# A change to a kernel

A Trainium2 kernel in raw Bass. Each change is traced through the code before it is run; then its result is given, and at the end why.

## The inputs

From the reference program:

~~~python
kernel_name = 'mk_adj_ffn_d2_adj_r2_713ed9'
~~~

The reference program's inputs, by name, type and shape:

~~~text
x: float32 [2048, 128]
adj: int32 [2048, 2048]
L0_gnn_W_gcn: float32 [127, 127]
L0_gnn_W_att: float32 [128, 128]
L0_gnn_a_att: float32 [256, 1]
L0_ffn_weight: float32 [128, 128]
L0_ffn_bias: float32 [128]
L1_gnn_W: float32 [128, 128]
L1_gnn_a: float32 [256, 1]
L1_ffn_Wq_pk: float32 [128, 1024]
L1_ffn_pk_keys: float32 [2, 128, 8, 64]
L1_ffn_Wq: float32 [128, 1024]
L1_ffn_keys_table: float32 [131072, 128]
L1_ffn_values_table: float32 [131072, 128]
L1_ffn_Wo: float32 [1024, 128]
~~~

## The kernel

This version passes the check below. Parts that the changes do not touch are left out, as marked.

~~~python
from contextlib import ExitStack
import concourse.bass as bass
from concourse import mybir
F32 = mybir.dt.float32
BF16 = mybir.dt.bfloat16
I32 = mybir.dt.int32
U32 = mybir.dt.uint32
ALU = mybir.AluOpType
ACT = mybir.ActivationFunctionType
X = mybir.AxisListType.X
P = 128
N = 2048
T = N // P
D = 128
G = 4
GT = T // G
GC = N // G
HEADS = 8
NKEY = 128
TOPK = 16
DK = D // 2
NKV = NKEY * NKEY
QSCALE = float(D) ** -0.5
LN_EPS = 1e-5
MASK_FILL = -9e15
CAUSAL_FILL = -1e30
LOWEST = -3.0e38
ARC_MIN = 1.0 + 1e-7
ARC_ROOT = 4.8828128e-4
NORM2_MIN = 1e-30
MIN_NORM = 1e-15
LNS_EPS = 1e-8
ALPHA = 0.2
RING = 4
QUARTERS = 4
QK = TOPK // QUARTERS
AHEAD = 4
ROWS = 2 * RING
ROW_SLOTS = (3, 6)
OUT_BANKS = ((0, 1, 5, 6), (1, 5, 6))
TURN_BANKS = (2, 3, 4)
GROUPS = [(0, 2), (2, 6), (6, 10), (10, 14), (14, 16)]
GROUP_AT = {21: 0, 47: 1, 62: 2}
QUERY_AT = {22: 0, 33: 1, 48: 2, 57: 3}
SIM_AT = {23: 0, 34: 1, 49: 2, 58: 3}
ELU_AT = {12: 0, 43: 1, 59: 2}
NORM_AT = {17: 0, 44: 1, 60: 2}
ROWS_AT = {21: 0, 47: 1, 62: 2}
BEST_AT = {36: 0, 44: 1, 60: 2}
LATE = {8, 10, 11, 14}
EARLY_ELU_AT = {28: 0, 44: 1, 60: 2}
WIDE_BANKS = (1, 2, 3, 0)
ROW_BANKS = (4, 5, 0, 1)
STAIRS = [(0, 1, 16), (1, 1, 8), (2, 2, 5), (4, 4, 3), (8, 8, 1)]
NCAND = sum(n * w for _, n, w in STAIRS)
class Count:
    def __init__(self):
        self.n = 0
    def one(self):
        self.n += 1
        return 1
def build(nc, x_d, adj_d, wg_d, watt_d, aatt_d, wffn_d, bffn_d, wgat_d, agat_d, wpkq_d, pkk_d, table_d, wo_d, out_d):
    with ExitStack() as ctx:
        def sb(name, shape, dt=F32):
            return ctx.enter_context(nc.sbuf_tensor(name, shape, dt))
        def sem(name):
            return ctx.enter_context(nc.semaphore(name))
        ps = ctx.enter_context(nc.psum_tensor("ps", [P, 8, 512], F32))
# ... lines 69 to 71 left out
        ring = sb("ring", [P, RING, TOPK, 2 * D])
# ... lines 73 to 89 left out
        def prow_of(layer, t):
            s = t % ROW_SLOTS[layer]
            return prow[:, s, :] if s < 3 else stagedf[:, s - 3, :]
# ... lines 93 to 95 left out
        ident = sb("ident", [P, P])
# ... lines 97 to 120 left out
        wpkq = sb("wpkq", [P, 2 * D])
        keyd = sb("keyd", [P, 2 * NKEY])
        wo = sb("wo", [P, D])
# ... lines 124 to 127 left out
        pos = sb("pos", [P, 2, TOPK], U32)
        half = sb("half", [P, 2, 2, TOPK])
        cand = sb("cand", [P, 2, NCAND])
        candr = sb("candr", [P, NCAND])
        best = sb("best", [P, 2, TOPK])
        bpos = sb("bpos", [P, TOPK], U32)
        bposf = sb("bposf", [P, TOPK])
        pick = sb("pick", [P, TOPK, NCAND])
        rowf = sb("rowf", [P, TOPK])
        rows = sb("rows", [P, ROWS, TOPK], U32)
        nbest = sb("nbest", [P, 2])
        wexp = sb("wexp", [P, 2, TOPK])
        wsum = sb("wsum", [P, 2])
        wrec = sb("wrec", [P, 2])
        wgt = sb("wgt", [P, 4, TOPK])
        hoff = sb("hoff", [P, 1])
        fin = sb("fin", [P, 4, D])
        kv_ps, end_ps = ps[:, 1, 2 * D:4 * D], ps[:, 0, 0:2 * D]
        iota_ps = ps[:, 0, 2 * D:2 * D + NCAND]
        cand_ps = ps[:, 0, 2 * D + NCAND:2 * D + 2 * NCAND]
        ident_ps = ps[:, 0, 3 * D:4 * D]
        def diag(t):
            return stagedf[:, 1 + t % 2, :].rearrange("p (k n) -> p k n", k=TOPK)
# ... lines 151 to 165 left out
        rows_ready, tr_full, tr_sb = sem("rows_ready"), sem("tr_full"), sem("tr_sb")
        prep_sb = sem("prep_sb")
        abs_ready, sgn_full, sgn_sb = sem("abs_ready"), sem("sgn_full"), sem("sgn_sb")
        t_ready, wide_full, s2w_ok = sem("t_ready"), sem("wide_full"), sem("s2w_ok")
        p_ready, p_used, pt_full, pt_sb = sem("p_ready"), sem("p_used"), sem("pt_full"), sem("pt_sb")
        hp_full, hp_free, sums_ok = sem("hp_full"), sem("hp_free"), sem("sums_ok")
        h_full, h_sb, s2_full, s2_sb = sem("h_full"), sem("h_sb"), sem("s2_full"), sem("s2_sb")
        bank7_free, act_ln = sem("bank7_free"), sem("act_ln")
        head_in, head_used, wo_in, wo_used = sem("head_in"), sem("head_used"), sem("wo_in"), sem("wo_used")
        qp_full, qp_sb, sim_full, sim_sb, sim_free = sem("qp_full"), sem("qp_sb"), sem("sim_full"), sem("sim_sb"), sem("sim_free")
        best_ready, wexp_ready, rows_full = sem("best_ready"), sem("wexp_ready"), sem("rows_full")
        gathered = [[sem(f"gathered{i}_{q}") for q in range(QUARTERS)] for i in range(RING)]
        slot_free, last_in = sem("slot_free"), sem("last_in")
        diag_ready, sum_full = sem("diag_ready"), sem("sum_full")
        kv_full, kt_full, kt_sb = sem("kv_full"), sem("kt_full"), sem("kt_sb")
        s_full, nmax_full, prob_full = sem("s_full"), sem("nmax_full"), sem("prob_full")
        ot_full, ot_sb, proj_full, bank1_free = sem("ot_full"), sem("ot_sb"), sem("proj_full"), sem("bank1_free")
        out_ready, out_done = sem("out_ready"), sem("out_done")
        block = ctx.enter_context(nc.Block())
        @block.sync
        def _(sp):
            x_t = x_d.rearrange("(t p) d -> p t d", p=P)
            for g in range(G):
                sp.dma_start(xs[:, g * GT:(g + 1) * GT, :], x_t[:, g * GT:(g + 1) * GT, :]).then_inc(in_x[g], 16)
            sp.wait_ge(in_fold, 16 * 4)
            sp.wait_ge(in_w, 16 * 3)
            for t in range(T):
                if t >= 3:
                    sp.wait_ge(staged_free, t - 2)
                sp.dma_start(staged[:, t % 3, :], adj_d[t * P:(t + 1) * P, :]).then_inc(in_adj[t % 3], 16)
            def load_head(h):
                sp.dma_start(wpkq[:, :], wpkq_d[h]).then_inc(head_in, 16)
                sp.dma_start(keyd[0:DK, 0:NKEY], pkk_d[h, 0:DK, :]).then_inc(head_in, 16)
                sp.dma_start(keyd[DK:2 * DK, NKEY:2 * NKEY], pkk_d[h, DK:2 * DK, :]).then_inc(head_in, 16)
            sp.wait_ge(const_ok, 1)
            load_head(0)
            sp.dma_start(wo[:, :], wo_d[0]).then_inc(wo_in, 16)
            with sp.Fori(1, HEADS) as h:
                sp.wait_ge(head_used, 1)
                sp.sem_inc(head_used, -1)
                load_head(h)
                sp.wait_ge(wo_used, 1)
                sp.sem_inc(wo_used, -1)
                sp.dma_start(wo[:, :], wo_d[h]).then_inc(wo_in, 16)
            sp.wait_ge(out_ready, 1)
            o = out_d.rearrange("(t p) d -> p t d", p=P)
            sp.dma_start(o[:, 0:T - 3, :], xs[:, 0:T - 3, :]).then_inc(out_done, 16)
            sp.wait_ge(out_ready, 2)
            sp.dma_start(o[:, T - 3:T, :], xs[:, T - 3:T, :]).then_inc(out_done, 16)
            sp.wait_ge(out_done, 32)
        @block.gpsimd
        def _(pool):
            nc.gpsimd.memset(wg, 0.0).then_inc(wg_zero, 1)
            nc.gpsimd.memset(keyd[:, :], 0.0).then_inc(const_pool, 1)
            nc.gpsimd.memset(ident[:, :], 0.0).then_inc(const_pool, 1)
            nc.gpsimd.memset(causal[:, :], 0.0).then_inc(const_pool, 1)
            nc.gpsimd.memset(hoff[:, :], 0.0).then_inc(const_pool, 1)
            pool.wait_ge(const_pool, 4)
            nc.gpsimd.affine_select(out=ident[:, :], in_=ident[:, :], compare_op=ALU.not_equal, fill=1.0,
                                    base=0, pattern=[[-1, P]], channel_multiplier=1).then_inc(const_pool, 1)
            nc.gpsimd.affine_select(out=causal[:, :], in_=causal[:, :], compare_op=ALU.is_ge, fill=CAUSAL_FILL,
                                    base=0, pattern=[[-1, P]], channel_multiplier=1).then_inc(const_pool, 1)
            nc.gpsimd.iota(iota[:, :], pattern=[[1, NCAND]], base=0, channel_multiplier=0,
                           allow_small_or_imprecise_dtypes=True).then_inc(const_pool, 1)
            pool.wait_ge(const_pool, 7)
            pool.sem_inc(const_ok, 1)
            for g in range(G):
                pool.wait_ge(norm_ok, G + g + 1)
                part = xs[:, g * GT:(g + 1) * GT, :]
                nc.gpsimd.tensor_tensor(part, part, bffn[:, :].unsqueeze(1).to_broadcast([P, GT, D]), ALU.add).then_inc(bias_ok, 1)
            def gather(t):
                pool.wait_ge(rows_full, 1)
                pool.sem_inc(rows_full, -1)
                pool.wait_ge(slot_free, 1)
                pool.sem_inc(slot_free, -1)
                for k in range(TOPK):
                    nc.gpsimd.indirect_dma_start(
                        ring[:, t % RING, k, :], None, table_d,
                        bass.IndirectOffsetOnAxis(ap=rows[:, t % ROWS, k:k + 1], axis=0),
                    ).then_inc(last_in if t == T - 1 and k == TOPK - 1 else gathered[t % RING][k // QK], 16)
            with pool.Fori(0, HEADS):
                for t in range(T):
                    gather(t)
        @block.vector
        def _(dve):
            v = nc.vector
            c = Count()
            S = [sc[:, i, :] for i in range(24)]
            def bc(a, w):
                return a.unsqueeze(2).to_broadcast([P, T, w])
            def ask():
                dve.wait_ge(from_act, 1)
                dve.sem_inc(from_act, -1)
            def moments(lo, hi):
                for t in range(lo, hi):
                    v.bn_stats(stats[:, t, :], xs[:, t, :]).then_inc(dve_done, c.one())
# ... lines 262 to 368 left out
            def masked(layer, t):
                col = slice(t, t + 1)
                if layer == 0:
                    dve.wait_ge(in_adj[t % 3], 16 * (t // 3 + 1))
                    v.tensor_scalar(maskb[:, t, :], staged[:, t % 3, :], 0.0, MASK_FILL, ALU.is_le, ALU.mult).then_inc(dve_done, c.one())
                    dve.wait_ge(dve_done, c.n)
                    dve.sem_inc(staged_free, 1)
                    if t >= ROW_SLOTS[0]:
                        dve.wait_ge(p_used, 1)
                        dve.sem_inc(p_used, -1)
                    v.tensor_tensor_reduce(prow_of(0, t), s2b[:, :], maskb[:, t, :], 1.0, LOWEST,
                                           ALU.add, ALU.max, mrow[:, t:t + 1]).then_inc(dve_done, c.one())
                    dve.wait_ge(dve_done, c.n)
                    v.tensor_tensor(mq[:, col], mrow[:, col], s1[:, col], ALU.add).then_inc(dve_done, c.one())
                    dve.wait_ge(dve_done, c.n)
                    v.tensor_tensor(nb[:, col], s1[:, col], mq[:, col], ALU.subtract).then_inc(t_ready, 1)
                    return
                if t == 0:
                    lifted(0)
                at = c.n
                if t + 1 < T:
                    lifted(t + 1)
                dve.wait_ge(dve_done, at)
                row = prow_of(1, t)
                v.tensor_tensor_reduce(row, row, maskb[:, t, :], 1.0, LOWEST,
                                       ALU.add, ALU.max, mrow[:, col]).then_inc(dve_done, c.one())
                dve.wait_ge(dve_done, c.n)
                v.tensor_scalar(nb[:, col], mrow[:, col], -1.0, None, ALU.mult).then_inc(t_ready, 1)
                if t % RING == RING - 1:
                    dve.sem_inc(slot_free, 1)
# ... lines 399 to 412 left out
            def rows_done(layer):
                dve.wait_ge(p_used, ROW_SLOTS[layer])
                dve.sem_inc(p_used, -ROW_SLOTS[layer])
            def early_elu_in(g):
                cols = slice(g * GC, (g + 1) * GC)
                v.tensor_scalar(hT[:, cols], uf[:, cols], 0.0, None, ALU.min).then_inc(to_act, 1)
# ... lines 419 to 439 left out
            def elu_in(g):
                lo, hi = GROUPS[g]
                part = u[:, lo:hi, :]
                dve.wait_ge(sums_ok, hi)
                v.reciprocal(rinv[:, lo:hi], rsum[:, lo:hi]).then_inc(dve_done, c.one())
                dve.wait_ge(dve_done, c.n)
                v.tensor_tensor(part, part, rinv[:, lo:hi].unsqueeze(2).to_broadcast([P, hi - lo, D]), ALU.mult).then_inc(dve_done, c.one())
                dve.wait_ge(dve_done, c.n)
                v.tensor_scalar(fin[:, 0:hi - lo, :], part, 0.0, None, ALU.min).then_inc(to_act, 1)
            def elu_out(g):
                lo, hi = GROUPS[g]
                part = fin[:, 0:hi - lo, :]
                ask()
                v.scalar_tensor_tensor(part, part, -1.0, u[:, lo:hi, :], ALU.add, ALU.max).then_inc(dve_done, c.one())
                dve.wait_ge(dve_done, c.n)
                v.tensor_tensor(xs[:, lo:hi, :], xs[:, lo:hi, :], part, ALU.add).then_inc(dve_done, c.one())
                dve.wait_ge(dve_done, c.n)
                for t in range(lo, hi):
                    v.bn_stats(stats[:, t, :], xs[:, t, :]).then_inc(dve_done, c.one())
                dve.wait_ge(dve_done, c.n)
                for t in range(lo, hi):
                    v.bn_aggr(mv[:, t, :], stats[:, t, :]).then_inc(dve_done, c.one())
                dve.wait_ge(dve_done, c.n)
                v.tensor_scalar(S[0][:, lo:hi], mv[:, lo:hi, 1], LN_EPS, None, ALU.add).then_inc(to_act, 1)
            def normal(g):
                lo, hi = GROUPS[g]
                var, tmp, r = S[0][:, lo:hi], S[1][:, lo:hi], S[2][:, lo:hi]
                ask()
                v.tensor_tensor(tmp, var, r, ALU.mult).then_inc(dve_done, c.one())
                dve.wait_ge(dve_done, c.n)
                v.tensor_tensor(tmp, tmp, r, ALU.mult).then_inc(dve_done, c.one())
                dve.wait_ge(dve_done, c.n)
                v.tensor_scalar(tmp, tmp, -0.5, 1.5, ALU.mult, ALU.add).then_inc(dve_done, c.one())
                dve.wait_ge(dve_done, c.n)
                v.tensor_tensor(r, r, tmp, ALU.mult).then_inc(dve_done, c.one())
                dve.wait_ge(dve_done, c.n)
                v.scalar_tensor_tensor(S[3][:, lo:hi], mv[:, lo:hi, 0], -1.0, r, ALU.mult, ALU.mult).then_inc(to_act, 1)
# ... lines 477 to 557 left out
            def settle():
                dve.wait_ge(dve_done, c.n)
# ... lines 560 to 572 left out
            def find_second(t):
                for p in range(2):
                    v.max(half[:, p, 0, 8:16], simr[:, p, :])
# ... lines 576 to 596 left out
            def find_best_second(t):
                v.max(best[:, t % 2, 8:16], candr[:, :]).then_inc(best_ready, 1)
            def find_best_index(t):
                v.tensor_copy(bposf[:, 0:8], bpos[:, 0:8])
                v.max_index(bpos[:, 8:16], best[:, t % 2, 8:16], candr[:, :])
            def look_up_1(t):
                v.tensor_copy(bposf[:, 8:16], bpos[:, 8:16])
            def look_up_2(t):
                v.tensor_tensor(pick[:, :, :], bposf[:, :].unsqueeze(2).to_broadcast([P, TOPK, NCAND]),
                                iota_ps.unsqueeze(1).to_broadcast([P, TOPK, NCAND]), ALU.is_equal)
            def look_up_3(t):
                v.tensor_tensor(pick[:, :, :], pick[:, :, :],
                                cand_ps.unsqueeze(1).to_broadcast([P, TOPK, NCAND]), ALU.mult)
            def look_up_4(t):
                v.tensor_reduce(rowf[:, :], pick[:, :, :], X, ALU.add)
            def look_up_5(t):
                v.tensor_copy(rows[:, t % ROWS, :], rowf[:, :]).then_inc(rows_full, 1)
            def weigh_1(t):
                dve.wait_ge(wexp_ready, 1)
                dve.sem_inc(wexp_ready, -1)
                v.reciprocal(wrec[:, t % 2:t % 2 + 1], wsum[:, t % 2:t % 2 + 1])
            def weigh_2(t):
                v.tensor_scalar(wgt[:, t % 4, :], wexp[:, t % 2, :], wrec[:, t % 2:t % 2 + 1], None, ALU.mult)
            def spread(t):
                v.tensor_tensor(diag(t), ident_ps.unsqueeze(1).to_broadcast([P, TOPK, P]),
                                wgt[:, t % 4, :].unsqueeze(2).to_broadcast([P, TOPK, P]), ALU.mult).then_inc(diag_ready, 1)
            def score_max(t):
                dve.wait_ge(s_full, 1)
# ... lines 625 to 637 left out
            def find_halves(t):
                find_start(t)
                if t == 0:
                    v.tensor_copy(iota_ps, iota[:, :])
                    v.tensor_copy(ident_ps, ident[:, :])
                v.drain()
                for f in (find_replace, find_second, find_index):
                    f(t)
                    v.drain()
            def find_all(t):
                for f in (find_rows, find_pairs, find_best, find_best_replace, find_best_second,
                          find_best_index, look_up_1, look_up_2, look_up_3, look_up_4):
                    f(t)
                    v.drain()
                look_up_5(t)
            def step(t, first, last):
                a = (t + AHEAD) % T
                begun = not (first and t == 0)
                find = begun and not (last and t >= T - AHEAD)
                out = not (first and t < 2)
                weigh = begun and not (last and t >= T - AHEAD + 1)
                if t == T - AHEAD and find:
                    v.tensor_scalar(hoff[:, :], hoff[:, :], float(NKV), None, ALU.add)
                if find:
                    find_start(a)
                if out:
                    add_out_1((t - 2) % T)
                v.drain()
                if find:
                    find_replace(a)
                if out:
                    add_out_2((t - 2) % T)
                v.drain()
                if find:
                    find_second(a)
                if begun:
                    score_max((t - 1) % T)
                if not (last and t == T - 1):
                    spread((t + 1) % T)
                v.drain()
                if find:
                    find_index(a)
                if weigh:
                    weigh_1((t + AHEAD - 1) % T)
                v.drain()
                if weigh:
                    weigh_2((t + AHEAD - 1) % T)
                if find:
                    find_all(a)
                if last and t == T - 1:
                    v.drain()
                    dve.sem_inc(out_ready, 1)
            def weigh(t):
                weigh_1(t)
                v.drain()
                weigh_2(t)
            dve.sem_inc(sim_free, 1)
# ... lines 695 to 703 left out
            elu_out(0)
            masked(1, 6)
            normal(0)
            masked(1, 7)
            masked(1, 8)
            find_halves(0)
            find_all(0)
            masked(1, 9)
            masked(1, 10)
            find_halves(1)
            find_all(1)
            weigh(0)
            elu_in(1)
            masked(1, 11)
            elu_out(1)
            masked(1, 12)
            normal(1)
            masked(1, 13)
            masked(1, 14)
            find_halves(2)
            find_all(2)
            weigh(1)
            elu_in(2)
            masked(1, 15)
            elu_out(2)
            find_halves(3)
            normal(2)
            elu_in(3)
            find_all(3)
            dve.wait_ge(p_used, 1)
            dve.sem_inc(p_used, -1)
            spread(0)
            weigh(2)
            find_halves(4)
            elu_out(3)
            find_all(4)
            normal(3)
            elu_in(4)
            elu_out(4)
            normal(4)
            dve.wait_ge(p_used, ROW_SLOTS[1] - 1)
            dve.sem_inc(p_used, -(ROW_SLOTS[1] - 1))
            weigh(AHEAD - 1)
            v.drain()
            for t in range(T):
# ... lines 749 to 770 left out
        def _(act):
            s = nc.scalar
            S = [sc[:, i, :] for i in range(24)]
# ... lines 774 to 781 left out
            act.dma_start(bffn[64:P, :], bffn_d.partition_broadcast(64)).then_inc(in_w, 16)
            def answer(out, in_, func, scale=1.0):
                act.wait_ge(to_act, 1)
                act.sem_inc(to_act, -1)
                s.activation(out, in_, func, scale=scale).then_inc(from_act, 1)
            def turned(reader):
                for g in range(G):
                    act.wait_ge(tr_full, 1)
                    act.sem_inc(tr_full, -1)
                    s.activation(aT[:, g * GC:(g + 1) * GC], ps[:, g, :], ACT.Copy).then_inc(reader, 1)
            def after_ln(out, ln, scale):
                act.wait_ge(act_ln, 1)
                act.sem_inc(act_ln, -1)
                return s.activation(out, ln, ACT.Exp, scale=scale)
# ... lines 796 to 808 left out
            def sinh_parts(x):
# ... lines 810 to 815 left out
                s.activation(S[18], S[17], ACT.Exp)
                s.activation(S[19], S[17], ACT.Exp, scale=-1.0).then_inc(from_act, 1)
            def turned(g):
                act.wait_ge(tr_full, 1)
                act.sem_inc(tr_full, -1)
                s.activation(aT[:, g * GC:(g + 1) * GC], ps[:, g, :], ACT.Copy).then_inc(tr_sb, 1)
            def squares(g, of, out, to):
                for i in range(GT):
                    t = g * GT + i
# ... lines 825 to 827 left out
            act.wait_ge(fold_full, 1)
            s.activation(fold[:, 0, :], ps[:, 4, 0:P], ACT.Copy).then_inc(fold_sb, 1)
            norm_roots()
            act.wait_ge(fold_full, 2)
            s.activation(wga, ps[:, 5, 0:P], ACT.Copy)
            s.activation(work[:, 2 * N + D:2 * N + 3 * D], ps[:, 5, P:3 * P], ACT.Copy).then_inc(fold_sb, 1)
            for g in range(G):
                turned(g)
                if g == 0:
                    act.wait_ge(fold_full, 3)
                    s.activation(w12[:, :, :].rearrange("p l k -> p (l k)"), ps[:, 6, 0:4], ACT.Copy).then_inc(fold_sb, 1)
                act.wait_ge(norm_ok, g + 1)
                squares(g, lambda t: xn[:, t, 1:D], S[3], u)
# ... lines 841 to 861 left out
            def attend(layer):
                def turned_probs(n):
                    act.wait_ge(pt_full, 1)
                    act.sem_inc(pt_full, -1)
                    s.activation(ptg[:, n % 3, :], ps[:, TURN_BANKS[n % 3], :], ACT.Copy).then_inc(pt_sb, 1)
                def probs(t):
                    row = prow_of(layer, t)
# ... lines 869 to 910 left out
            def summed(t):
                act.wait_ge(hp_full, 1)
                act.sem_inc(hp_full, -1)
                s.activation(u[:, t, :], ps[:, OUT_BANKS[1][t % len(OUT_BANKS[1])], 0:D], ACT.Copy).then_inc(sums_ok, 1)
            def rows_in(g):
                lo, hi = GROUPS[g]
# ... lines 917 to 927 left out
            def group_out(g):
                lo, hi = GROUPS[g]
                act.wait_ge(tr_full, 1)
                act.sem_inc(tr_full, -1)
                s.activation(aT[:, lo * P:hi * P], ps[:, 7, 0:(hi - lo) * P], ACT.Copy).then_inc(bank7_free, 1)
            def query_out():
                act.wait_ge(qp_full, 1)
                act.sem_inc(qp_full, -1)
                s.activation(qpk[:, :], ps[:, 7, 0:P], ACT.Copy).then_inc(qp_sb, 1)
            def sim_out(t):
                act.wait_ge(sim_full, 1)
                act.sem_inc(sim_full, -1)
                s.activation(sim[:, t % 2, :], ps[:, 7, 2 * P:4 * P], ACT.Copy).then_inc(sim_sb, 1)
                s.activation(qT[:, t % 8, :], ps[:, 7, P:2 * P], ACT.Copy, scale=QSCALE).then_inc(bank7_free, 1)
            def exp_best(t):
                act.wait_ge(best_ready, 1)
                act.sem_inc(best_ready, -1)
                s.activation(wexp[:, t % 2, :], best[:, t % 2, :], ACT.Exp, bias=nbest[:, t % 2:t % 2 + 1],
                             accum_out=wsum[:, t % 2:t % 2 + 1]).then_inc(wexp_ready, 1)
            def kv_out(t, of=kv_ps):
                act.wait_ge(sum_full, 1)
                act.sem_inc(sum_full, -1)
                act.sem_inc(slot_free, 1)
                s.activation(kv[:, t, :], of, ACT.Copy).then_inc(kv_full, 1)
            attend(0)
            for g in range(G):
# ... lines 954 to 983 left out
            for w in range(G):
                act.wait_ge(wide_full, G + w + 1)
                s.activation(s2w[:, w * GC:(w + 1) * GC], s2b[:, w * GC:(w + 1) * GC], ACT.Copy, scale=ALPHA).then_inc(s2w_ok, 1)
            for g in range(G):
                act.wait_ge(h_full, 1)
                act.sem_inc(h_full, -1)
                s.activation(hBf[:, g * GC:(g + 1) * GC], ps[:, ROW_BANKS[g], :], ACT.Copy).then_inc(h_sb, 1)
            attend(1)
            query_out()
# ... lines 993 to 999 left out
            def project_out(t):
                act.wait_ge(qp_full, 1)
                act.sem_inc(qp_full, -1)
                s.activation(qpk[:, :], ps[:, 2, 0:P], ACT.Copy)
                s.activation(qT[:, t % 8, :], ps[:, 2, P:2 * P], ACT.Copy, scale=QSCALE).then_inc(qp_sb, 1)
                act.wait_ge(sim_full, 1)
                act.sem_inc(sim_full, -1)
                if t == T - 1:
                    act.sem_inc(head_used, 1)
                s.activation(sim[:, t % 2, :], ps[:, 3, 0:2 * P], ACT.Copy).then_inc(sim_sb, 1)
            def softmax(t):
                act.wait_ge(nmax_full, 1)
                act.sem_inc(nmax_full, -1)
                L = (t + 1) * P
                s.activation(prob[:, t % 2, 0:L], ps[:, 4:8, :].rearrange("p b n -> p (b n)")[:, 0:L], ACT.Exp,
                             bias=nmax[:, t % 2:t % 2 + 1], accum_out=psum_row[:, t % 4:t % 4 + 1]).then_inc(prob_full, 1)
            def turned_out(t, parity, key=None):
                for b in range(t // 4 + 1):
                    if key and b == 2:
                        kv_out(key, end_ps)
                        key_out(key)
                    n = min(4, t + 1 - 4 * b)
                    act.wait_ge(pt_full, 1)
                    act.sem_inc(pt_full, -1)
                    s.activation(pts[:, (parity + b) % 2, 0:n * P], ps[:, 2 + (parity + b) % 2, 0:n * P],
                                 ACT.Copy).then_inc(pt_sb, 1)
                act.wait_ge(ot_full, 1)
                act.sem_inc(ot_full, -1)
                s.activation(oT[:, :], ps[:, 1, 0:P], ACT.Copy).then_inc(ot_sb, 1)
            def key_out(t):
                act.wait_ge(kt_full, 1)
                act.sem_inc(kt_full, -1)
                s.activation(kT[:, t * P:(t + 1) * P], ps[:, 2, 0:P], ACT.Copy).then_inc(kt_sb, 1)
            def step(t, first, last):
                if not (last and t >= T - AHEAD + 1):
                    exp_best((t + AHEAD - 1) % T)
                if not (last and t >= T - AHEAD - 1):
                    project_out((t + AHEAD + 1) % T)
                if last and t == T - 1:
                    softmax(t - 1)
                    turned_out(t - 1, PARITY[t - 1], t)
                    return
                if first and t == 0:
                    key_out(0)
                    return
                softmax((t - 1) % T)
                if t > 0:
                    kv_out(t)
                turned_out((t - 1) % T, PARITY[(t - 1) % T])
                if t == 0:
                    kv_out(0)
                key_out(t)
            for t in range(T):
                step(t, True, False)
            with act.Fori(1, HEADS - 1):
                for t in range(T):
                    step(t, False, False)
            for t in range(T):
                step(t, False, True)
            softmax(T - 1)
            turned_out(T - 1, PARITY[T - 1])
        @block.tensor
        def _(pe):
            m = nc.tensor
            def turn(g, passes):
# ... lines 1065 to 1069 left out
            pe.wait_ge(in_wg, 16)
            m.transpose(ps[:, 4, 0:P], wg, ident[:, :]).then_inc(fold_full, 1)
            pe.wait_ge(in_fold, 16 * 4)
            pe.wait_ge(fold_sb, 1)
            m.matmul(ps[:, 5, 0:P], fold[:, 0, :], watt[:, :], start=True, stop=True)
            m.matmul(ps[:, 5, P:2 * P], watt[:, :], fold[:, 0, :], start=True, stop=True)
            m.transpose(ps[:, 5, 2 * P:3 * P], wgat[:, :], ident[:, :]).then_inc(fold_full, 1)
            def tangent(g):
                pe.wait_ge(tr_sb, 1)
# ... lines 1079 to 1106 left out
            def operands_ready():
                pe.wait_ge(h_sb, G)
                pe.sem_inc(h_sb, -G)
                pe.wait_ge(s2_sb, 1)
                pe.sem_inc(s2_sb, -1)
# ... lines 1112 to 1168 left out
            def group(g):
                lo, hi = GROUPS[g]
                pe.wait_ge(rows_ready, 1)
                pe.sem_inc(rows_ready, -1)
                if g > 0:
                    pe.wait_ge(bank7_free, 1)
                    pe.sem_inc(bank7_free, -1)
                for i in range(hi - lo):
                    ins = m.transpose(ps[:, 7, i * P:(i + 1) * P], normed[:, i, :], ident[:, :])
                ins.then_inc(tr_full, 1)
            def query(t):
                if t == 0:
                    pe.wait_ge(head_in, 48)
                    pe.sem_inc(head_in, -48)
                pe.wait_ge(bank7_free, 1)
                pe.sem_inc(bank7_free, -1)
                pe.wait_ge(sim_free, 1)
                pe.sem_inc(sim_free, -1)
                cols = aT[:, t * P:(t + 1) * P]
                m.matmul(ps[:, 7, 0:P], wpkq[:, 0:D], cols, start=True, stop=True)
                m.matmul(ps[:, 7, P:2 * P], wpkq[:, D:2 * D], cols, start=True, stop=True).then_inc(qp_full, 1)
            def similar():
                pe.wait_ge(qp_sb, 1)
                pe.sem_inc(qp_sb, -1)
                m.matmul(ps[:, 7, 2 * P:4 * P], qpk[:, :], keyd[:, :], start=True, stop=True).then_inc(sim_full, 1)
            attend(0)
            for g in range(G):
# ... lines 1196 to 1220 left out
            def rows_out(g):
                if g >= 2:
                    pe.wait_ge(wide_full, G + g - 1)
                for i in range(GT):
                    t = g * GT + i
                    ins = m.matmul(ps[:, ROW_BANKS[g], i * P:(i + 1) * P], aT[:, t * P:(t + 1) * P], wgat[:, :], start=True, stop=True)
                ins.then_inc(h_full, 1)
# ... lines 1228 to 1233 left out
                direct(g)
            own_terms(0)
            own_terms(1)
            for g in range(G):
                rows_out(g)
            operands_ready()
            def landed(h, t, q):
                per = [16 * (QK - (q == QUARTERS - 1 and s == T - 1)) for s in range(t % RING, T, RING)]
                pe.wait_ge(gathered[t % RING][q], h * sum(per) + sum(per[:t // RING + 1]))
            def bank1():
                pe.wait_ge(bank1_free, 1)
                pe.sem_inc(bank1_free, -1)
            def kv_copied():
                pe.wait_ge(kv_full, 1)
                pe.sem_inc(kv_full, -1)
            def sums(h, t, quarters, to=kv_ps):
                for q in quarters:
                    if q == 0:
                        pe.wait_ge(diag_ready, 1)
                        pe.sem_inc(diag_ready, -1)
                    landed(h, t, q)
                    for k in range(q * QK, (q + 1) * QK):
                        if t == T - 1 and k == TOPK - 1:
                            pe.wait_ge(last_in, h * 16 + 16)
                        ins = m.matmul(to, diag(t)[:, k, :], ring[:, t % RING, k, :], start=(k == 0), stop=(k == TOPK - 1))
                    if q == QUARTERS - 1:
                        ins.then_inc(sum_full, 1)
            attend(1)
            query(AHEAD)
            similar()
            bank1()
            sums(0, 0, range(QUARTERS))
            group(3)
            group(4)
            pe.wait_ge(bank7_free, 1)
            pe.sem_inc(bank7_free, -1)
            def project(t):
                if t == 0:
                    pe.wait_ge(head_in, 48)
                    pe.sem_inc(head_in, -48)
                pe.wait_ge(sim_free, 1)
                pe.sem_inc(sim_free, -1)
                cols = aT[:, t * P:(t + 1) * P]
                m.matmul(ps[:, 2, 0:P], wpkq[:, 0:D], cols, start=True, stop=True)
                m.matmul(ps[:, 2, P:2 * P], wpkq[:, D:2 * D], cols, start=True, stop=True).then_inc(qp_full, 1)
                pe.wait_ge(qp_sb, 1)
                pe.sem_inc(qp_sb, -1)
                m.matmul(ps[:, 3, 0:2 * P], qpk[:, :], keyd[:, :], start=True, stop=True).then_inc(sim_full, 1)
            def turn_keys(t):
                m.transpose(ps[:, 2, 0:P], kv[:, t, 0:D], ident[:, :]).then_inc(kt_full, 1)
            def scores(t):
                pe.wait_ge(kt_sb, 1)
                pe.sem_inc(kt_sb, -1)
                past_scores(t)
                own_scores(t)
            def past_scores(t):
                for at in range(0, t * P, 512):
                    w = min(512, t * P - at)
                    ins = m.matmul(ps[:, 4 + at // 512, 0:w], qT[:, t % 8, :], kT[:, at:at + w], start=True, stop=True)
                return ins if t else None
            def own_scores(t):
                own = ps[:, 4 + t // 4, t * P % 512:t * P % 512 + P]
                m.matmul(own, ident[:, :], causal[:, :], start=True, stop=False)
                m.matmul(own, qT[:, t % 8, :], kT[:, t * P:(t + 1) * P], start=False, stop=True).then_inc(s_full, 1)
            def exponentials():
                pe.wait_ge(prob_full, 1)
                pe.sem_inc(prob_full, -1)
            def values(t, parity, bank_free, key=None):
                last = t // 4
                def turn_probs(b):
                    for j in range(4 * b, min(4 * b + 4, t + 1)):
                        ins = m.transpose(ps[:, 2 + (parity + b) % 2, j % 4 * P:(j % 4 + 1) * P],
                                          prob[:, t % 2, j * P:(j + 1) * P], ident[:, :])
                    ins.then_inc(pt_full, 1)
                turn_probs(0)
                bank_free()
                for b in range(last + 1):
                    if b < last and not (key and b == 1):
                        turn_probs(b + 1)
                    pe.wait_ge(pt_sb, 1)
                    pe.sem_inc(pt_sb, -1)
                    for j in range(4 * b, min(4 * b + 4, t + 1)):
                        ins = m.matmul(ps[:, 1, 0:P], kv[:, j, D:2 * D], pts[:, (parity + b) % 2, j % 4 * P:(j % 4 + 1) * P],
                                       start=(j == 0), stop=(j == t))
                    if key and b == 1:
                        sums(HEADS - 1, key, (QUARTERS - 1,), end_ps)
                        kv_copied()
                        turn_keys(key)
                        pe.wait_ge(kt_sb, 1)
                        pe.sem_inc(kt_sb, -1)
                        own_scores(key)
                        turn_probs(b + 1)
                ins.then_inc(ot_full, 1)
                if t == 0:
                    pe.wait_ge(wo_in, 16)
                    pe.sem_inc(wo_in, -16)
                pe.wait_ge(ot_sb, 1)
                pe.sem_inc(ot_sb, -1)
                m.matmul(ps[:, 1, P:2 * P], oT[:, :], wo[:, :], start=True, stop=True).then_inc(proj_full, 1)
            def step(h, t, first, last):
                if not (last and t >= T - AHEAD - 1):
                    project((t + AHEAD + 1) % T)
                if first and t == 0:
                    kv_copied()
                    turn_keys(0)
                    scores(0)
                    return
                if last and t == T - 1:
                    sums(h, t, (0,), end_ps)
                    exponentials()
                    past_scores(t).then_inc(s_full, 1)
                    sums(h, t, (1, 2), end_ps)
                    values(t - 1, PARITY[t - 1], bank1, t)
                    return
                if t == 0:
                    exponentials()
                    values(T - 1, PARITY[T - 1], bank1)
                    bank1()
                    sums(h, 0, range(QUARTERS))
                    kv_copied()
                else:
                    if t > 1:
                        bank1()
                    sums(h, t, range(QUARTERS))
                    exponentials()
                    values(t - 1, PARITY[t - 1], kv_copied)
                turn_keys(t)
                scores(t)
            for t in range(T):
                step(0, t, True, False)
            with pe.Fori(1, HEADS - 1) as h:
                for t in range(T):
                    step(h, t, False, False)
# ... lines 1367 to 1370 left out
PARITY = [sum(s // 4 + 1 for s in range(t)) % 2 for t in range(T)]
def kernel(x, adj, L0_gnn_W_gcn, L0_gnn_W_att, L0_gnn_a_att, L0_ffn_weight, L0_ffn_bias, L1_gnn_W, L1_gnn_a,
# ... lines 1373 to 1395 left out
    args = [nc.dram_tensor(n, a.shape, mybir.dt.from_np(a.dtype), kind="ExternalInput").ap() for n, a in arrays.items()]
    args.append(nc.dram_tensor("out", (N, D), F32, kind="ExternalOutput").ap())
# ... lines 1398 to 1401 left out
~~~

## The check

Each version is built for the chip and then run in the instruction-level simulator with its race detector on. The run must end, and the outputs must be finite and agree with the reference within bounds. A version can fail by a data race, a semaphore race, a deadlock, NaN or inf, wrong values, a read of memory that it has not written, or a refusal by the build. The simulator fills memory that was never written with NaN and refuses most reads of bytes that still belong to an earlier tile.

## Change 1, to the kernel above

~~~diff
--- before.py
+++ after.py
@@ -5,6 +5,7 @@
 BF16 = mybir.dt.bfloat16
 I32 = mybir.dt.int32
 U32 = mybir.dt.uint32
+U8 = mybir.dt.uint8
 ALU = mybir.AluOpType
 ACT = mybir.ActivationFunctionType
 X = mybir.AxisListType.X
@@ -36,6 +37,10 @@
 QK = TOPK // QUARTERS
 AHEAD = 4
 ROWS = 2 * RING
+ROW_BYTES = 2 * D * 4
+LOADED = 32
+def by_rows(t, first):
+    return t % RING == RING - 1 and not (first and t == RING - 1)
 ROW_SLOTS = (3, 6)
 OUT_BANKS = ((0, 1, 5, 6), (1, 5, 6))
 TURN_BANKS = (2, 3, 4)
@@ -134,6 +139,8 @@
         bposf = sb("bposf", [P, TOPK])
         pick = sb("pick", [P, TOPK, NCAND])
         rowf = sb("rowf", [P, TOPK])
+        rowl = sb("rowl", [P, TOPK])
+        offs = sb("offs", [1, P], I32)
         rows = sb("rows", [P, ROWS, TOPK], U32)
         nbest = sb("nbest", [P, 2])
         wexp = sb("wexp", [P, 2, TOPK])
@@ -171,11 +178,12 @@
         hp_full, hp_free, sums_ok = sem("hp_full"), sem("hp_free"), sem("sums_ok")
         h_full, h_sb, s2_full, s2_sb = sem("h_full"), sem("h_sb"), sem("s2_full"), sem("s2_sb")
         bank7_free, act_ln = sem("bank7_free"), sem("act_ln")
-        head_in, head_used, wo_in, wo_used = sem("head_in"), sem("head_used"), sem("wo_in"), sem("wo_used")
+        head_in, wo_in, wo_used = sem("head_in"), sem("wo_in"), sem("wo_used")
         qp_full, qp_sb, sim_full, sim_sb, sim_free = sem("qp_full"), sem("qp_sb"), sem("sim_full"), sem("sim_sb"), sem("sim_free")
         best_ready, wexp_ready, rows_full = sem("best_ready"), sem("wexp_ready"), sem("rows_full")
         gathered = [[sem(f"gathered{i}_{q}") for q in range(QUARTERS)] for i in range(RING)]
-        slot_free, last_in = sem("slot_free"), sem("last_in")
+        slot_free = sem("slot_free")
+        rowl_full, offs_full, offs_sb, rows_in_sem = sem("rowl_full"), sem("offs_full"), sem("offs_sb"), sem("rows_in_sem")
         diag_ready, sum_full = sem("diag_ready"), sem("sum_full")
         kv_full, kt_full, kt_sb = sem("kv_full"), sem("kt_full"), sem("kt_sb")
         s_full, nmax_full, prob_full = sem("s_full"), sem("nmax_full"), sem("prob_full")
@@ -200,13 +208,24 @@
             sp.wait_ge(const_ok, 1)
             load_head(0)
             sp.dma_start(wo[:, :], wo_d[0]).then_inc(wo_in, 16)
-            with sp.Fori(1, HEADS) as h:
-                sp.wait_ge(head_used, 1)
-                sp.sem_inc(head_used, -1)
-                load_head(h)
-                sp.wait_ge(wo_used, 1)
-                sp.sem_inc(wo_used, -1)
-                sp.dma_start(wo[:, :], wo_d[h]).then_inc(wo_in, 16)
+            table_bytes = table_d.rearrange("r d -> (r d)").bitcast(U8).rearrange("(o n) -> o n", o=1)
+            def fetch_rows():
+                sp.wait_ge(offs_sb, 1)
+                sp.sem_inc(offs_sb, -1)
+                for c in range(0, P, LOADED):
+                    _, at = nc.values_load_multi_w_load_instructions(
+                        offs[0:1, c:c + LOADED], engines=(mybir.EngineType.SP,), min_val=0, max_val=(HEADS * NKV - 1) * ROW_BYTES,
+                        skip_runtime_bounds_check_because="row numbers are sums of a head's offset and two positions")
+                    for i in range(LOADED):
+                        sp.dma_start(ring[c + i:c + i + 1, RING - 1, TOPK - 1, :].bitcast(U8),
+                                     table_bytes[:, bass.ds(at[i], ROW_BYTES)]).then_inc(rows_in_sem, 16)
+            for t in range(T):
+                if by_rows(t, True):
+                    fetch_rows()
+            with sp.Fori(1, HEADS):
+                for t in range(T):
+                    if by_rows(t, False):
+                        fetch_rows()
             sp.wait_ge(out_ready, 1)
             o = out_d.rearrange("(t p) d -> p t d", p=P)
             sp.dma_start(o[:, 0:T - 3, :], xs[:, 0:T - 3, :]).then_inc(out_done, 16)
@@ -233,19 +252,21 @@
                 pool.wait_ge(norm_ok, G + g + 1)
                 part = xs[:, g * GT:(g + 1) * GT, :]
                 nc.gpsimd.tensor_tensor(part, part, bffn[:, :].unsqueeze(1).to_broadcast([P, GT, D]), ALU.add).then_inc(bias_ok, 1)
-            def gather(t):
+            def gather(t, first):
                 pool.wait_ge(rows_full, 1)
                 pool.sem_inc(rows_full, -1)
                 pool.wait_ge(slot_free, 1)
                 pool.sem_inc(slot_free, -1)
-                for k in range(TOPK):
+                for k in range(TOPK - by_rows(t, first)):
                     nc.gpsimd.indirect_dma_start(
                         ring[:, t % RING, k, :], None, table_d,
                         bass.IndirectOffsetOnAxis(ap=rows[:, t % ROWS, k:k + 1], axis=0),
-                    ).then_inc(last_in if t == T - 1 and k == TOPK - 1 else gathered[t % RING][k // QK], 16)
-            with pool.Fori(0, HEADS):
+                    ).then_inc(gathered[t % RING][k // QK], 16)
+            for t in range(T):
+                gather(t, True)
+            with pool.Fori(1, HEADS):
                 for t in range(T):
-                    gather(t)
+                    gather(t, False)
         @block.vector
         def _(dve):
             v = nc.vector
@@ -607,10 +628,14 @@
             def look_up_3(t):
                 v.tensor_tensor(pick[:, :, :], pick[:, :, :],
                                 cand_ps.unsqueeze(1).to_broadcast([P, TOPK, NCAND]), ALU.mult)
-            def look_up_4(t):
-                v.tensor_reduce(rowf[:, :], pick[:, :, :], X, ALU.add)
-            def look_up_5(t):
-                v.tensor_copy(rows[:, t % ROWS, :], rowf[:, :]).then_inc(rows_full, 1)
+            def row_numbers(t, first):
+                return rowl if by_rows(t, first) else rowf
+            def look_up_4(t, first):
+                v.tensor_reduce(row_numbers(t, first)[:, :], pick[:, :, :], X, ALU.add)
+            def look_up_5(t, first):
+                if by_rows(t, first):
+                    dve.sem_inc(rowl_full, 1)
+                v.tensor_copy(rows[:, t % ROWS, :], row_numbers(t, first)[:, :]).then_inc(rows_full, 1)
             def weigh_1(t):
                 dve.wait_ge(wexp_ready, 1)
                 dve.sem_inc(wexp_ready, -1)
@@ -644,12 +669,14 @@
                 for f in (find_replace, find_second, find_index):
                     f(t)
                     v.drain()
-            def find_all(t):
+            def find_all(t, first):
                 for f in (find_rows, find_pairs, find_best, find_best_replace, find_best_second,
-                          find_best_index, look_up_1, look_up_2, look_up_3, look_up_4):
+                          find_best_index, look_up_1, look_up_2, look_up_3):
                     f(t)
                     v.drain()
-                look_up_5(t)
+                look_up_4(t, first)
+                v.drain()
+                look_up_5(t, first)
             def step(t, first, last):
                 a = (t + AHEAD) % T
                 begun = not (first and t == 0)
@@ -683,7 +710,7 @@
                 if weigh:
                     weigh_2((t + AHEAD - 1) % T)
                 if find:
-                    find_all(a)
+                    find_all(a, first and t < T - AHEAD)
                 if last and t == T - 1:
                     v.drain()
                     dve.sem_inc(out_ready, 1)
@@ -707,11 +734,11 @@
             masked(1, 7)
             masked(1, 8)
             find_halves(0)
-            find_all(0)
+            find_all(0, True)
             masked(1, 9)
             masked(1, 10)
             find_halves(1)
-            find_all(1)
+            find_all(1, True)
             weigh(0)
             elu_in(1)
             masked(1, 11)
@@ -721,7 +748,7 @@
             masked(1, 13)
             masked(1, 14)
             find_halves(2)
-            find_all(2)
+            find_all(2, True)
             weigh(1)
             elu_in(2)
             masked(1, 15)
@@ -729,14 +756,14 @@
             find_halves(3)
             normal(2)
             elu_in(3)
-            find_all(3)
+            find_all(3, True)
             dve.wait_ge(p_used, 1)
             dve.sem_inc(p_used, -1)
             spread(0)
             weigh(2)
             find_halves(4)
             elu_out(3)
-            find_all(4)
+            find_all(4, True)
             normal(3)
             elu_in(4)
             elu_out(4)
@@ -1004,8 +1031,6 @@
                 s.activation(qT[:, t % 8, :], ps[:, 2, P:2 * P], ACT.Copy, scale=QSCALE).then_inc(qp_sb, 1)
                 act.wait_ge(sim_full, 1)
                 act.sem_inc(sim_full, -1)
-                if t == T - 1:
-                    act.sem_inc(head_used, 1)
                 s.activation(sim[:, t % 2, :], ps[:, 3, 0:2 * P], ACT.Copy).then_inc(sim_sb, 1)
             def softmax(t):
                 act.wait_ge(nmax_full, 1)
@@ -1030,11 +1055,23 @@
                 act.wait_ge(kt_full, 1)
                 act.sem_inc(kt_full, -1)
                 s.activation(kT[:, t * P:(t + 1) * P], ps[:, 2, 0:P], ACT.Copy).then_inc(kt_sb, 1)
-            def step(t, first, last):
+            def offsets_out():
+                act.wait_ge(offs_full, 1)
+                act.sem_inc(offs_full, -1)
+                s.activation(offs[:, :], ps[0:1, 2, 0:P], ACT.Copy, scale=float(ROW_BYTES)).then_inc(offs_sb, 1)
+            def load_head(h):
+                act.dma_start(wpkq[:, :], wpkq_d[h]).then_inc(head_in, 16)
+                act.dma_start(keyd[0:DK, 0:NKEY], pkk_d[h, 0:DK, :]).then_inc(head_in, 16)
+                act.dma_start(keyd[DK:2 * DK, NKEY:2 * NKEY], pkk_d[h, DK:2 * DK, :]).then_inc(head_in, 16)
+            def step(h, t, first, last):
                 if not (last and t >= T - AHEAD + 1):
                     exp_best((t + AHEAD - 1) % T)
                 if not (last and t >= T - AHEAD - 1):
                     project_out((t + AHEAD + 1) % T)
+                if t + AHEAD + 1 == T - 1 and not last:
+                    load_head(h + 1)
+                if t % RING == 0 and not (first and t == 0):
+                    offsets_out()
                 if last and t == T - 1:
                     softmax(t - 1)
                     turned_out(t - 1, PARITY[t - 1], t)
@@ -1046,16 +1083,20 @@
                 if t > 0:
                     kv_out(t)
                 turned_out((t - 1) % T, PARITY[(t - 1) % T])
+                if t == 1 and not first:
+                    act.wait_ge(wo_used, 1)
+                    act.sem_inc(wo_used, -1)
+                    act.dma_start(wo[:, :], wo_d[h]).then_inc(wo_in, 16)
                 if t == 0:
                     kv_out(0)
                 key_out(t)
             for t in range(T):
-                step(t, True, False)
-            with act.Fori(1, HEADS - 1):
+                step(0, t, True, False)
+            with act.Fori(1, HEADS - 1) as h:
                 for t in range(T):
-                    step(t, False, False)
+                    step(h, t, False, False)
             for t in range(T):
-                step(t, False, True)
+                step(HEADS - 1, t, False, True)
             softmax(T - 1)
             turned_out(T - 1, PARITY[T - 1])
         @block.tensor
@@ -1237,24 +1278,29 @@
             for g in range(G):
                 rows_out(g)
             operands_ready()
-            def landed(h, t, q):
-                per = [16 * (QK - (q == QUARTERS - 1 and s == T - 1)) for s in range(t % RING, T, RING)]
-                pe.wait_ge(gathered[t % RING][q], h * sum(per) + sum(per[:t // RING + 1]))
+            def landed(h, t, q, first):
+                def per(first):
+                    return [16 * (QK - (q == QUARTERS - 1 and by_rows(s, first))) for s in range(t % RING, T, RING)]
+                if first:
+                    pe.wait_ge(gathered[t % RING][q], sum(per(True)[:t // RING + 1]))
+                else:
+                    pe.wait_ge(gathered[t % RING][q], (h - 1) * sum(per(False)) + sum(per(True)) + sum(per(False)[:t // RING + 1]))
             def bank1():
                 pe.wait_ge(bank1_free, 1)
                 pe.sem_inc(bank1_free, -1)
             def kv_copied():
                 pe.wait_ge(kv_full, 1)
                 pe.sem_inc(kv_full, -1)
-            def sums(h, t, quarters, to=kv_ps):
+            def sums(h, t, quarters, first, to=kv_ps):
                 for q in quarters:
                     if q == 0:
                         pe.wait_ge(diag_ready, 1)
                         pe.sem_inc(diag_ready, -1)
-                    landed(h, t, q)
+                    landed(h, t, q, first)
                     for k in range(q * QK, (q + 1) * QK):
-                        if t == T - 1 and k == TOPK - 1:
-                            pe.wait_ge(last_in, h * 16 + 16)
+                        if by_rows(t, first) and k == TOPK - 1:
+                            pe.wait_ge(rows_in_sem, 16 * P)
+                            pe.sem_inc(rows_in_sem, -16 * P)
                         ins = m.matmul(to, diag(t)[:, k, :], ring[:, t % RING, k, :], start=(k == 0), stop=(k == TOPK - 1))
                     if q == QUARTERS - 1:
                         ins.then_inc(sum_full, 1)
@@ -1262,7 +1308,7 @@
             query(AHEAD)
             similar()
             bank1()
-            sums(0, 0, range(QUARTERS))
+            sums(0, 0, range(QUARTERS), True)
             group(3)
             group(4)
             pe.wait_ge(bank7_free, 1)
@@ -1316,7 +1362,7 @@
                         ins = m.matmul(ps[:, 1, 0:P], kv[:, j, D:2 * D], pts[:, (parity + b) % 2, j % 4 * P:(j % 4 + 1) * P],
                                        start=(j == 0), stop=(j == t))
                     if key and b == 1:
-                        sums(HEADS - 1, key, (QUARTERS - 1,), end_ps)
+                        sums(HEADS - 1, key, (QUARTERS - 1,), False, end_ps)
                         kv_copied()
                         turn_keys(key)
                         pe.wait_ge(kt_sb, 1)
@@ -1330,31 +1376,37 @@
                 pe.wait_ge(ot_sb, 1)
                 pe.sem_inc(ot_sb, -1)
                 m.matmul(ps[:, 1, P:2 * P], oT[:, :], wo[:, :], start=True, stop=True).then_inc(proj_full, 1)
+            def turn_offsets():
+                pe.wait_ge(rowl_full, 1)
+                pe.sem_inc(rowl_full, -1)
+                m.transpose(ps[0:1, 2, 0:P], rowl[:, TOPK - 1:TOPK], ident[:, :]).then_inc(offs_full, 1)
             def step(h, t, first, last):
                 if not (last and t >= T - AHEAD - 1):
                     project((t + AHEAD + 1) % T)
+                if t % RING == 0 and not (first and t == 0):
+                    turn_offsets()
                 if first and t == 0:
                     kv_copied()
                     turn_keys(0)
                     scores(0)
                     return
                 if last and t == T - 1:
-                    sums(h, t, (0,), end_ps)
+                    sums(h, t, (0,), False, end_ps)
                     exponentials()
                     past_scores(t).then_inc(s_full, 1)
-                    sums(h, t, (1, 2), end_ps)
+                    sums(h, t, (1, 2), False, end_ps)
                     values(t - 1, PARITY[t - 1], bank1, t)
                     return
                 if t == 0:
                     exponentials()
                     values(T - 1, PARITY[T - 1], bank1)
                     bank1()
-                    sums(h, 0, range(QUARTERS))
+                    sums(h, 0, range(QUARTERS), False)
                     kv_copied()
                 else:
                     if t > 1:
                         bank1()
-                    sums(h, t, range(QUARTERS))
+                    sums(h, t, range(QUARTERS), first)
                     exponentials()
                     values(t - 1, PARITY[t - 1], kv_copied)
                 turn_keys(t)
~~~

### Trace

**Step 1. The diff, in order.**
- Constants: U8, ROW_BYTES = 1024, LOADED = 32, `by_rows`, true for t = 3, 7, 11, 15 except t = 3 of head 0.
- Buffers `rowl` [P,16] F32 and `offs` [1,128] I32, about 0.6 KiB per partition.
- Semaphores: `head_used` and `last_in` go; `rowl_full`, `offs_full`, `offs_sb`, `rows_in_sem` come.
- SP: the head/wo loop goes; `fetch_rows` issues 128 one-row DMAs into `ring[p, 3, 15, :]`.
- Pool: head 0 is unrolled; k = 15 is omitted on by_rows tiles.
- DVE: `look_up_4` writes `rowl` or `rowf`; `look_up_5` adds a `rowl_full` increment; `find_all` gets `first`.
- ACT: `offsets_out` (bank 2 to `offs`), `load_head` and the wo load.
- PE: `landed` counts per head kind, a wait on `rows_in_sem`, and `turn_offsets` into `ps[0:1, 2, 0:P]`.

**Step 2. Do the trip counts agree?** In DVE step t, a = (t+4)%16. In head 0, t = 3, 7, 11 give a = 7, 11, 15 with first True, all by_rows. At t = 15, `first and t < T - AHEAD` is False, so a = 3 is judged as `by_rows(3, False)`, which is True and belongs to head 1. The prologue call `find_all(3, True)` uses `rowf`. PE and ACT turn at t = 4, 8, 12 in head 0 (tiles 7, 11, 15) and at 0, 4, 8, 12 afterwards (tiles 3, 7, 11, 15). SP fetches 3 times, then 4 per head. The last head has find only up to t = 11, whose a is 15, used at step 12. The total is 31 on all four engines.

**Step 3. Gather counts.** For slot 3, quarter 3: per(True) = [64, 48, 48, 48], sum 208; per(False) = 48 × 4 = 192. Head 1, tile 3 waits for 0 + 208 + 48 = 256. Pool has posted 208 in head 0 plus 48. Head 7, tile 15 waits for 6·192 + 208 + 192 = 1552, and Pool's total is 208 + 7·192 = 1552. Other slots give 256 per head. Tile 15 of the last head takes `sums(..., False, ...)` at every printed call. The counts agree.

**Step 4. `rowl` handoff.** `look_up_4(t, first)` is followed by `v.drain()`, then `dve.sem_inc(rowl_full, 1)`. A sequencer increment is no completion signal by itself, but the drain in front waits until the engine is idle. The Trainium skill's PSUM page describes a drain that way. Can DVE overwrite `rowl` before PE reads it? It writes in steps 3 and 7; PE reads in step 4. DVE step 7 calls `score_max(6)`, whose `dve.wait_ge(s_full, 1)` is met by `own_scores(6)` in PE step 6, issued after the step 4 transpose. The TensorE page of the Trainium skill says matmuls complete in program order. Ordered.

**Step 5. Transpose legality and values.** The input is [128,1] F32, the identity is 128×128 F32, the output [1,128] F32 in PSUM partition 0. Row numbers stay below 131072. ACT multiplies by 1024, a power of two, so the result, at most 134216704, is exact in fp32 although above 2^24, and it fits I32. `offs` is SBUF, so ACT may write it.

**Step 6. Bank 2 before and after.** Before: `project` waits `qp_sb`, posted by the second ACT read of bank 2, so bank 2 is read out. At last-head t = 12 `project` is absent; the previous use is `turn_keys(11)`, and `scores` waited for `kt_sb`. After: could `turn_probs(0)` overwrite the offsets while ACT reads them? Every such step calls `exponentials()` first. `prob_full` is posted by `softmax`, which ACT issues after `offsets_out`, and its queue is FIFO. Between the two PE only writes bank 1. ACT reading sim from bank 3 is another bank. No accumulation group is open in bank 2.

**Step 7. Does SP overwrite a ring row still in use?** SP never waits `slot_free`. Tile 7 reuses the row of tile 3. PE issues `sums` of tile 3 in step 3 and `turn_offsets` in step 4; the transpose completes after those matmuls, then `offs_full`, ACT, `offs_sb`, SP. Tile 3 of head h+1 follows `sums(15)` through step 0 the same way. Pool's k ≤ 14 writes touch other bytes. Earlier use of the ring's memory is over, since the Pool write of tile 3 in head 0 and its sums come first.

**Step 8. `offs` and `rows_in_sem` reuse.** ACT rewrites `offs` at step 8 after `offs_full`, posted after PE waited `rows_in_sem` ≥ 2048 in `sums(7)`. All 128 DMAs had landed, and each chunk's loads precede its DMAs on SP. The one shared semaphore is read only at its full total, so partial fills cannot mislead. The −2048 precedes `turn_offsets`, hence precedes any next increment.

**Step 9. Addresses.** `ring[p:p+1, 3, 15, :]` is 256 fp32 = 1024 bytes; the source is `bass.ds(at[i], 1024)` in a byte view of the table. Shapes are [1,1024] both. The maximum start plus 1024 equals the table's 134217728 bytes. Source and destination have the same dtype, which SP's queue needs. Thirty-two loaded registers at a time is the builder's matter; no printed line shows its limit.

**Step 10. Moved head load.** Removed waits: SP's `head_used`. ACT now issues `load_head(h + 1)` at t = 10, after `project_out(15)`, which waited `sim_full`; that matmul was the last reader of `keyd`, with `wpkq` read before. PE needs it in step 11 (`project(0)`), waits 48, subtracts 48. Loads for heads 1 to 7 come from h = 0 to 6. The old `head_in` count is consumed long before.

**Step 11. Moved wo load, a deadlock?** PE in `values(0)` posts `ot_full`, then waits `wo_in`. ACT finishes `turned_out(0)`, posting `ot_sb`, then waits `wo_used`. The increment of `wo_used` is in left-out lines. The old code needed it while PE stood at the same `wo_in` wait, so it does not need PE to move further. ACT has only `key_out(1)` left in the step, which itself needs PE. No cycle shows. Trips are 6 + 1 = 7, as before.

**Step 12. Deadlock around the turn.** In step 4 ACT order is `exp_best`, `project_out`, `offsets_out`, `softmax`; PE order is `project`, `turn_offsets`, sums, `exponentials`. They match. PE's step 4 needs DVE step 3 to finish; that needs `s_full(2)`, `proj_full(1)`, `wexp(6)` and sim of 7, all from PE step 2 or from ACT step 3. SP needs nothing but `offs_sb`, and PE waits for the rows only at step 7.

**Step 13. Weighing.** No fault appears in the printed lines. The riskiest access is SP's write to slot 3, row 15 without `slot_free`; it closes through `m.transpose(...).then_inc(offs_full, 1)`, issued after the sums. What remains open is the builder's handling of many loaded registers and the unseen `wo_used` line. The forecast is a pass.

Verdict before the run: it passes the check (chance of passing: 80 in 100).

### Result

The version passed the check. It also gave the right result on a Trainium2 chip.

## Why change 1 passed

A near version read memory that it had not written, or went out of bounds:

~~~text
OOBError: RegAP byte_offset=4294943482 out of bounds for memref table with byte size max_offset=134217728
~~~

From that version to this one:

~~~diff
--- before.py
+++ after.py
@@ -1382,8 +1382,8 @@
                 m.transpose(ps[0:1, 2, 0:P], rowl[:, TOPK - 1:TOPK], ident[:, :]).then_inc(offs_full, 1)
             def step(h, t, first, last):
+                if not (last and t >= T - AHEAD - 1):
+                    project((t + AHEAD + 1) % T)
                 if t % RING == 0 and not (first and t == 0):
                     turn_offsets()
-                if not (last and t >= T - AHEAD - 1):
-                    project((t + AHEAD + 1) % T)
                 if first and t == 0:
                     kv_copied()
~~~

The easiest place to break is PSUM bank 2. `turn_offsets()` writes `ps[0:1, 2, 0:P]`, and `project` writes `ps[:, 2, 0:P]` over it. ACT always runs `project_out` before `offsets_out`.

Here PE also projects first. `project` passes `pe.wait_ge(qp_sb, 1)`, posted by ACT's second read of bank 2, before the transpose. The next writer that can reach bank 2 is `turn_probs` in `values`. It comes behind `exponentials()`, whose `prob_full` comes from `softmax`, queued after `offsets_out` on ACT. The Trainium skill calls that queue strict FIFO.

The near version transposed first. `offs_full` was posted, but PE went on to `project`, and nothing made it wait for ACT's read of the offsets. ACT stood at `qp_full`, so the projection had replaced the offsets before `offsets_out` ran. The message gives byte offset 4294943482, which as a signed 32-bit value is −23814. That is no multiple of 1024, so it is no row number times `ROW_BYTES`. It is likely a projection value near −23.26 times 1024.

The rule comes from the code: the order in which PE fills the same columns of a shared bank must match the order in which ACT empties them. The semaphore counts alone did not catch the swap.

The trace in hindsight. The forecast was right. Step 6 decided it: it closed bank 2 on both sides, with `qp_sb` before the transpose and `exponentials()` after it. Step 12 also matched the PE and ACT orders, though only against deadlock. Step 13 ranked SP's ring write as the riskiest access; the near version's run points at bank 2. The counts 31, 256, 1552 and 134216704 recompute. The result settles the doubt about the builder and 32 loaded registers, and shows that `wo_used` causes no deadlock. Step 11 rested partly on the left-out increment of `wo_used`, and step 4 took the part of `score_max` that is left out as harmless.

To carry over. When a new transpose borrows a PSUM bank that another producer also fills, check that the filling engine and the emptying engine take the two uses in the same order, and that each refill waits for the earlier contents to be read.
